# A change to a kernel

A Trainium2 kernel in Tile for eight cores. Each change is traced through the code before it is run; then its result is given, and at the end why.

## The inputs

From the reference program:

~~~python
kernel_name = 'mk_seq_preln_d1_jaxref_r8_403096'
~~~

The reference program's inputs, by name, type and shape, before any split over the cores:

~~~text
L0_attn_inputs: bfloat16 [8, 1024, 128]
L0_attn_ln_gamma: bfloat16 [128]
L0_attn_ln_beta: bfloat16 [128]
L0_attn_Wq: bfloat16 [16, 16]
L0_attn_bq: bfloat16 [16]
L0_attn_Wk: bfloat16 [16, 16]
L0_attn_bk: bfloat16 [16]
L0_attn_Wv: bfloat16 [16, 16]
L0_attn_bv: bfloat16 [16]
L0_attn_Wp: bfloat16 [16, 16]
L0_attn_u_bias: bfloat16 [8, 16]
L0_attn_v_bias: bfloat16 [8, 16]
L0_attn_Wo: bfloat16 [128, 128]
L0_attn_bo: bfloat16 [128]
L0_ffn_Wr1: bfloat16 [128, 64]
L0_ffn_br1: bfloat16 [64]
L0_ffn_ln_scale: bfloat16 [64]
L0_ffn_ln_bias: bfloat16 [64]
L0_ffn_Wr2: bfloat16 [64, 8]
L0_ffn_br2: bfloat16 [8]
L0_ffn_W1: bfloat16 [8, 128, 1024]
L0_ffn_b1: bfloat16 [8, 1024]
L0_ffn_W2: bfloat16 [8, 512, 128]
L0_ffn_b2: bfloat16 [8, 128]
~~~

## The kernel

This version passes the check below.

~~~python
import math
import numpy as np
import concourse.bass as bass
import concourse.tile as tile
from concourse import mybir
BF = mybir.dt.bfloat16
F32 = mybir.dt.float32
AF = mybir.ActivationFunctionType
OP = mybir.AluOpType
AX = mybir.AxisListType
S, E, H, DH, NT = 1024, 128, 8, 16, 8
NEX, FF = 8, 512
ISC = 1.0 / math.sqrt(128.0)
NPRE = 0
BOUND2 = 64.0 * 75.0 * 75.0
def input_shard_spec():
    return {"L0_attn_inputs": (("core_a", "core_b", "hbm"), None, None)}
def _consts():
    import ml_dtypes
    bf = ml_dtypes.bfloat16
    p = np.arange(128)
    h, c = p // 16, p % 16
    ident = np.eye(128)
    bd = (h[:, None] == h[None, :]).astype(float)
    P0 = np.zeros((128, 2, 128))
    P1 = np.zeros((128, 2, 128))
    P2 = np.zeros((128, 2, 128))
    for i in range(128):
        g, hl = divmod(h[i], 4)
        P0[i, g, 32 * hl + c[i]] = 1
        P1[i, g, 32 * hl + 16 + c[i]] = 1
        if c[i] % 2 == 1:
            P2[i, g, 32 * hl + 16 + c[i] - 1] = -1
        else:
            P2[i, g, 32 * hl + 16 + c[i] + 1] = 1
    selE = np.zeros((128, 4))
    for r in range(128):
        if r % 32 < 16:
            selE[r, r // 32] = 1
    emask = np.ones((128, 64))
    emask[127, 56:64] = 0
    sel8 = np.zeros((128, 8))
    sel8[p, h] = 1
    rep = np.zeros((128, 128))
    rep[c, p] = 1
    small = np.concatenate(
        [ident, bd, rep, P1.reshape(128, 256), P2.reshape(128, 256),
         -P2.reshape(128, 256), P0.reshape(128, 256), selE, emask, sel8], axis=1)
    offs = {}
    o = 0
    for n, w in [("ident", 128), ("bd", 128), ("rep", 128), ("P1", 256), ("P2", 256), ("P2n", 256), ("P0", 256),
                 ("selE", 4), ("emask", 64), ("sel8", 8)]:
        offs[n] = (o, w)
        o += w
    div = np.exp(np.arange(0, E, 2, dtype=np.float32) * np.float32(-math.log(10000.0) / E)).astype(np.float64)
    w = div[p // 2]
    n = np.arange(1026)
    C = np.cos(w[:, None] * n)
    Sn = np.sin(w[:, None] * n)
    PE = np.where((p % 2 == 0)[:, None], Sn, C)[:, :1024]
    trig = np.stack([C[:, 1023::-1], Sn[:, 1023::-1], C[:, 1:1025], Sn[:, 1:1025], PE])
    return small.astype(bf), offs, trig.astype(bf), ident.astype(np.float32)
def kernel(tc, ins, outs):
    nc = tc.nc
    out = outs[0][:, :, :]
    I = {k.replace("L0_attn_", "a_").replace("L0_ffn_", "f_"): v[(slice(None),) * len(v.shape)] for k, v in ins.items()}
    V, A, G, T, SY = nc.vector, nc.scalar, nc.gpsimd, nc.tensor, nc.sync
    small_np, offs, trig_np, id32_np = _consts()
    small_d = nc.inline_tensor(small_np, name="csmall")
    trig_d = nc.inline_tensor(trig_np, name="ctrig")
    id32_d = nc.inline_tensor(id32_np, name="cid32")
    from contextlib import ExitStack
    with ExitStack() as ctx:
        pool = ctx.enter_context(tc.sbuf_pool(name="pers", bufs=1))
        ps = ctx.enter_context(tc.psum_pool(name="ps", bufs=1))
        def sc(shape, dt=F32):
            return ps.tile(shape, dt, name="sc", tag="sc", bufs=3)
        def acc(shape, dt=F32):
            return ps.tile(shape, dt, name="acc", tag="acc", bufs=1)
        def cxt(shape, dt=F32):
            return ps.tile(shape, dt, name="cx", tag="cx", bufs=1)
        def t_(shape, dt, name):
            return pool.tile(shape, dt, name=name, tag=name)
        work = ctx.enter_context(tc.sbuf_pool(name="work", bufs=1))
        manual = ExitStack()
        manual.enter_context(tc.manual_schedule())
        x_sb = t_([128, NT, E], BF, "x_sb")
        xv = I["a_inputs"][0].rearrange("(h p t) e -> h p t e", h=2, p=128)
        cs = t_([128, small_np.shape[1]], BF, "cs")
        ws = t_([16, 4, 16], BF, "ws")
        rows = t_([6, 128], BF, "rows")
        eps = t_([128, 4], F32, "eps")
        G.memset(eps[:, 0:1], 1e-10)
        G.memset(eps[:, 1:2], 1.0)
        for hf in range(2):
            SY.dma_start(out=x_sb[:, 4 * hf:4 * hf + 4], in_=xv[hf])
        for i, k in ((3, "Wp"), (0, "Wq"), (1, "Wk"), (2, "Wv")):
            G.dma_start(out=ws[:, i], in_=I["a_" + k][:, :])
        SY.dma_start(out=cs[:, 0:384], in_=small_d[:, 0:384])
        junk = t_([128, 8], F32, "junk")
        A.activation(out=junk[:, 0:1], in_=eps[:, 1:2], func=AF.Sqrt)
        for i, k in enumerate(["ln_gamma", "ln_beta"]):
            SY.dma_start(out=rows[i:i + 1, :], in_=I["a_" + k].unsqueeze(0))
        for i, k in enumerate(["bq", "bk"]):
            A.dma_start(out=rows[4 + i:5 + i, :].rearrange("o (h d) -> o h d", h=8), in_=I["a_" + k].unsqueeze(0).unsqueeze(0).broadcast_to([1, 8, 16]))
        for i, k in enumerate(["u_bias", "v_bias"]):
            SY.dma_start(out=rows[2 + i:3 + i, :], in_=I["a_" + k].rearrange("h d -> (h d)").unsqueeze(0))
        trigs = [work.tile([128, 1024], BF, name="trig%d" % i, tag="gg", bufs=4) for i in range(4)] + [t_([128, 1024], BF, "trig4")]
        SY.dma_start(out=trigs[2][:], in_=trig_d[2])
        SY.dma_start(out=trigs[3][:], in_=trig_d[3])
        SY.dma_start(out=cs[:, 384:], in_=small_d[:, 384:])
        for i in (4, 0, 1):
            SY.dma_start(out=trigs[i][:], in_=trig_d[i])
        def con(n):
            o, w = offs[n]
            return cs[:, o:o + w]
        bvb = t_([128, 16], BF, "bvb")
        SY.dma_start(out=bvb[:], in_=I["a_bv"].partition_broadcast(128))
        bob = t_([128, 128], BF, "bob")
        SY.dma_start(out=bob[:], in_=I["a_bo"].partition_broadcast(128))
        big = pool.tile([128, 16384], BF, name="w1r", tag="big", bufs=1)
        w1 = big[:, 0:8192].rearrange("p (e f) -> p e f", e=NEX)
        SY.dma_start(out=w1, in_=I["f_W1"].rearrange("e d f -> d e f"))
        w1c = big[:, 8192:16384].rearrange("p (e f) -> p e f", e=NEX)
        SY.dma_start(out=w1c, in_=I["f_W1"][:, 0, :].partition_broadcast(128))
        wo = t_([128, 128], BF, "wo")
        SY.dma_start(out=wo[:], in_=I["a_Wo"][:, :])
        id32 = t_([128, 128], F32, "id32")
        SY.dma_start(out=id32[:], in_=id32_d[:, :])
        rb = t_([128, 64], BF, "rb")
        SY.dma_start(out=rb[:], in_=I["f_br1"].partition_broadcast(128))
        lncb = t_([128, 2], BF, "lncb")
        for i, k in enumerate(["ln_scale", "ln_bias"]):
            SY.dma_start(out=lncb[:, i:i + 1], in_=I["f_" + k].unsqueeze(1).unsqueeze(0).broadcast_to([2, 64, 1]))
        br2b = t_([128, 8], BF, "br2b")
        SY.dma_start(out=br2b[:], in_=I["f_br2"].partition_broadcast(128))
        wr1 = t_([128, 64], BF, "wr1")
        SY.dma_start(out=wr1[:], in_=I["f_Wr1"][:, :])
        wr2b = t_([128, 8], BF, "wr2b")
        for i in range(2):
            SY.dma_start(out=wr2b[64 * i:64 * i + 64, :], in_=I["f_Wr2"][:, :])
        b2s = t_([8, 128], BF, "b2s")
        SY.dma_start(out=b2s[:], in_=I["f_b2"][:, :])
        w2 = t_([128, NEX, 4, 128], BF, "w2")
        SY.dma_start(out=w2[:], in_=I["f_W2"].rearrange("e (c f) d -> f e c d", f=128))
        ident = con("ident")
        bd3 = con("bd").rearrange("p (h d) -> p h d", h=8)
        st0 = t_([128, NT, 6], F32, "st0")
        mv0 = t_([128, NT, 2], F32, "mv0")
        r0 = t_([128, NT], F32, "r0")
        nb0 = t_([128, NT], F32, "nb0")
        z = work.tile([128, 2048], BF, name="zq", tag="gT", bufs=3)[:, 0:1024].rearrange("p (t e) -> p t e", t=NT)
        xnT = t_([128, 1032], BF, "xnT")
        colf = t_([128, 8], F32, "colf")
        colb = t_([128, 3], BF, "colb")
        wbd = t_([128, 4, 8, 16], BF, "wbd")
        wpad = t_([128, 2, 8, 32], BF, "wpad")
        wrep = t_([128, 4, 16], BF, "wrep")
        wT = t_([128, 2, 128], BF, "wT")
        wqp = t_([128, 128], BF, "wqp")
        a = t_([128, 1032], BF, "a")
        tCA, tSA, tCB, tSB = [work.tile([128, 1032], BF, name=n, tag=n, bufs=1) for n in ("tCA", "tSA", "tCB", "tSB")]
        QA = t_([128, 2, 1024], BF, "QA")
        QB = t_([128, 2, 1024], BF, "QB")
        K = t_([128, 2, 1032], BF, "K")
        pbias = t_([128, 2, 2], F32, "pbias")
        Vt = t_([128, NT, 8, 32], BF, "Vt")
        Vs = t_([128, NT, 8, 16], BF, "Vs")
        Vd = pool.tile([128, 2, NT, 8, 32], BF, name="Vd", tag="wbc1", bufs=1)
        G.memset(wpad[:], 0.0)
        G.memset(xnT[:, 1024:1032], 0.0)
        G.memset(a[:, 1024:1032], 0.0)
        G.memset(tCB[:, 1024:1032], 0.0)
        G.memset(tSB[:, 1024:1032], 0.0)
        G.memset(K[:, :, 1024:1032], 0.0)
        G.memset(Vt[:, 0:3], 0.0)
        def ln_stats(src, t0, t1, st, mv):
            for t in range(t0, t1):
                V.bn_stats(out=st[:, t, :], in_=src[:, t, :])
            for t in range(t0, t1):
                V.bn_aggr(out=mv[:, t, :], in_=st[:, t, :])
        wr_ps = acc([128, 64])
        T.matmul(wr_ps[:], lhsT=con("rep")[0:16, :], rhs=ws[:].rearrange("p w d -> p (w d)"), start=True, stop=True)
        rw_ps = sc([128, 6], BF)
        T.transpose(rw_ps[:], rows[:], ident[0:6, 0:6])
        def sqrt_r0(hf):
            ts = slice(4 * hf, 4 * hf + 4)
            A.activation(out=r0[:, ts], in_=mv0[:, ts, 1], func=AF.Sqrt, scale=1.0 + 1e-5, bias=eps[:, 0:1])
        def scale_z(hf):
            ts = slice(4 * hf, 4 * hf + 4)
            V.reciprocal(out=r0[:, ts], in_=r0[:, ts])
            V.scalar_tensor_tensor(out=nb0[:, ts], in0=mv0[:, ts, 0], scalar=-1.0, in1=r0[:, ts], op0=OP.mult, op1=OP.mult)
            for t in range(4 * hf + 3, 4 * hf + 4):
                A.activation(out=z[:, t], in_=x_sb[:, t], func=AF.Identity, scale=r0[:, t:t + 1], bias=nb0[:, t:t + 1])
            for t in range(4 * hf, 4 * hf + 3):
                V.tensor_scalar(out=z[:, t], in0=x_sb[:, t], scalar1=mv0[:, t, 0:1], scalar2=r0[:, t:t + 1], op0=OP.subtract, op1=OP.mult)
        def trans_z(hf):
            zp = sc([128, 4, 128], BF)
            for t in range(4):
                T.transpose(zp[:, t], z[:, 4 * hf + t], ident)
            dst = xnT[:, 512 * hf:512 * hf + 512].rearrange("e (p t) -> e t p", t=4)
            if hf == 0:
                A.activation(out=dst, in_=zp[:], func=AF.Identity, scale=colf[:, 0:1], bias=colf[:, 1:2])
            else:
                V.tensor_scalar(out=dst, in0=zp[:], scalar1=colf[:, 0:1], scalar2=colf[:, 1:2], op0=OP.mult, op1=OP.add)
        ln_stats(x_sb, 0, 4, st0, mv0)
        sqrt_r0(0)
        ln_stats(x_sb, 4, 8, st0, mv0)
        A.activation(out=wrep[:], in_=wr_ps[:].rearrange("p (w d) -> p w d", w=4), func=AF.Copy)
        sqrt_r0(1)
        for dst, i in ((wbd[:, 3], 3), (wbd[:, 0], 0), (wpad[:, 0, :, 0:16], 0), (wpad[:, 1, :, 0:16], 1), (wbd[:, 2], 2)):
            G.tensor_tensor(out=dst, in0=bd3, in1=wrep[:, i, :].unsqueeze(1).broadcast_to([128, 8, 16]), op=OP.mult)
        G.memset(Vt[:, 3:8], 0.0)
        G.memset(Vd[64:128, 0], 0.0)
        G.memset(Vd[0:64, 1], 0.0)
        G.memset(Vt[:, :, :, 16:17], 1.0)
        scale_z(0)
        scale_z(1)
        V.tensor_copy(out=colf[:, 0:6], in_=rw_ps[:])
        V.tensor_tensor(out=colb[:, 2:3], in0=colf[:, 4:5], in1=colf[:, 3:4], op=OP.add)
        V.tensor_tensor(out=colb[:, 0:1], in0=colf[:, 4:5], in1=colf[:, 2:3], op=OP.add)
        V.tensor_copy(out=colb[:, 1:2], in_=colf[:, 5:6])
        wT_ps = sc([128, 2, 128], BF)
        for i in range(2):
            T.transpose(wT_ps[:, i], wbd[:, 3 - 3 * i].rearrange("p h d -> p (h d)"), ident)
        A.activation(out=wT[:], in_=wT_ps[:], func=AF.Copy)
        trans_z(0)
        wqp_ps = acc([128, 129])
        T.matmul(wqp_ps[:, 0:128], lhsT=wT[:, 1], rhs=wT[:, 0], start=True, stop=True, skip_group_check=True)
        T.matmul(wqp_ps[:, 128:129], lhsT=wT[:, 0], rhs=colb[:, 2:3], start=False, stop=True, skip_group_check=True)
        V.tensor_copy(out=wqp[:], in_=wqp_ps[:, 0:128])
        V.tensor_copy(out=colf[:, 7:8], in_=wqp_ps[:, 128:129])
        trans_z(1)
        H2 = [slice(0, 512), slice(512, 1024)]
        def P(n, g):
            return con(n)[:, 128 * g:128 * g + 128]
        def wg(i, g):
            return wpad[:, i, 4 * g:4 * g + 4].rearrange("p h d -> p (h d)")
        def projA(hf):
            ap_ = sc([128, 512])
            T.matmul(ap_[:], lhsT=wqp[:], rhs=xnT[:, H2[hf]], start=True, stop=True)
            A.activation(out=a[:, H2[hf]], in_=ap_[:], func=AF.Identity, bias=colf[:, 7:8])
        def mulB(sl):
            V.tensor_tensor(out=tCB[:, sl], in0=a[:, sl], in1=trigs[2][:, sl], op=OP.mult)
            V.tensor_tensor(out=tSB[:, sl], in0=a[:, sl], in1=trigs[3][:, sl], op=OP.mult)
        def mulA(hf):
            sl = H2[hf]
            G.tensor_tensor(out=tCA[:, sl], in0=a[:, sl], in1=trigs[0][:, sl], op=OP.mult)
            G.tensor_tensor(out=tSA[:, sl], in0=a[:, sl], in1=trigs[1][:, sl], op=OP.mult)
        def projK(g, hf, al=acc):
            sl = H2[hf]
            kp = al([128, 512])
            T.matmul(kp[:], lhsT=wg(1, g), rhs=xnT[:, sl], start=True, stop=False)
            T.matmul(kp[:], lhsT=P("P1", g), rhs=trigs[4][:, sl], start=False, stop=True)
            V.tensor_scalar(out=K[:, g, sl], in0=kp[:], scalar1=pbias[:, g, 1:2], scalar2=None, op0=OP.add)
        def projQ(g, A_, hf, al=acc):
            sl = H2[hf]
            qp = al([128, 512])
            rs = sl if A_ else slice(512 * hf + 1, 512 * hf + 513)
            T.matmul(qp[:], lhsT=wg(0, g), rhs=xnT[:, sl], start=True, stop=False)
            T.matmul(qp[:], lhsT=P("P1", g), rhs=(tCA if A_ else tCB)[:, rs], start=False, stop=False)
            T.matmul(qp[:], lhsT=P("P2" if A_ else "P2n", g), rhs=(tSA if A_ else tSB)[:, rs], start=False, stop=True)
            dst = (QA if A_ else QB)[:, g, sl]
            if al is acc:
                V.tensor_scalar(out=dst, in0=qp[:], scalar1=pbias[:, g, 0:1], scalar2=None, op0=OP.add)
            else:
                A.activation(out=dst, in_=qp[:], func=AF.Identity, bias=pbias[:, g, 0:1])
        projA(0)
        projA(1)
        A.activation(out=junk[:, 1:2], in_=a[:, 1023:1024], func=AF.Exp)
        mulA(0)
        pb_ps = acc([128, 2, 2])
        for g in range(2):
            T.matmul(pb_ps[:, g, :], lhsT=P("P0", g), rhs=colb[:, 0:2], start=(g == 0), stop=True, skip_group_check=True)
        mulB(H2[0])
        V.tensor_copy(out=pbias[:], in_=pb_ps[:])
        mulB(slice(512, 520))
        projK(0, 1, sc)
        projQ(0, False, 0, sc)
        projK(0, 0)
        mulA(1)
        wv = wbd[:, 2].rearrange("p h d -> p (h d)")
        bv4 = bvb[:].unsqueeze(1).broadcast_to([128, 32, 16])
        def copyV(hf):
            for h_ in range(2):
                r = slice(64 * h_, 64 * h_ + 64)
                V.tensor_copy(out=Vd[r, h_, 4 * hf:4 * hf + 4], in_=Vt[r, 4 * hf:4 * hf + 4])
        def projV(s, hfs=(0, 1)):
            for hf in hfs:
                vp = acc([128, 4, 128])
                for t in range(4):
                    if s == 0:
                        cl = xnT[:, 512 * hf + 128 * t:512 * hf + 128 * t + 128]
                    else:
                        cl = xnT[:, 512 * hf + t + 1:512 * hf + t + 510:4]
                    T.matmul(vp[:, t], lhsT=cl, rhs=wv, start=(t == 0), stop=True, skip_group_check=True)
                dst = Vt[:, 4 * hf:4 * hf + 4, :, 0:16] if s == 0 else Vs[:, 4 * hf:4 * hf + 4]
                V.tensor_tensor(out=dst.rearrange("p t h d -> p (t h) d"), in0=vp[:].rearrange("p t (h d) -> p (t h) d", h=8), in1=bv4, op=OP.add)
        prod = t_([128, 2, 1024], BF, "prod")
        zt = t_([128, 128], BF, "zt")
        G.memset(zt[:], 0.0)
        def keep_warm(cx, n):
            for _ in range(n):
                T.matmul(cx[:], lhsT=zt[:], rhs=cs[:, 0:512], start=False, stop=False, skip_group_check=True)
        Es = t_([128, NT, 8], F32, "Es")
        xbo = t_([128, NT, 128], F32, "xbo")
        x2 = t_([128, NT, 128], F32, "x2")
        sdp = {}
        def sd_prod(g):
            V.tensor_tensor(out=prod[:, g], in0=QA[:, g], in1=K[:, g, 1:1025], op=OP.mult)
        def sd_mm():
            ep = acc([128, NT, 8])
            sdp[0] = ep
            for t in range(NT):
                o = 512 * (t // 4) + t % 4
                for g in range(2):
                    T.matmul(ep[:, t, 4 * g:4 * g + 4], lhsT=prod[:, g, o:o + 509:4], rhs=con("selE"), start=(t == 0 and g == 0), stop=True, skip_group_check=True)
            A.activation(out=Es[:], in_=ep[:], func=AF.Exp, scale=ISC)
        def sd_mask():
            V.tensor_tensor(out=Es[:], in0=Es[:], in1=con("emask").rearrange("p (t h) -> p t h", t=NT), op=OP.mult)
        sqt = {}
        sqs = {}
        nrm = t_([128, 4], F32, "nrm")
        nr1 = t_([1, 4], F32, "nr1")
        flag = t_([1, 1], mybir.dt.int32, "flag")
        def bound_sq(i):
            src = [a[:, 0:1024], QA[:, 0], QA[:, 1], K[:, 0, 0:1024], K[:, 1, 0:1024]][i]
            if i // 2 not in sqt:
                sqt[i // 2] = work.tile([128, 2048], BF, name="sq", tag="gT", bufs=3)
            sqs[i] = sqt[i // 2][:, 1024 * (i % 2):1024 * (i % 2) + 1024]
            V.tensor_tensor(out=sqs[i], in0=src, in1=src, op=OP.mult)
        bps = {}
        def bound_mm():
            bp = acc([128, 3, 8, 8])
            for t in range(NT):
                for i in range(5):
                    o = ((i + 1) // 2, 4 * ((i + 1) % 2)) if i else (0, 0)
                    w = 4 if i else 8
                    T.matmul(bp[:, o[0], t, o[1]:o[1] + w], lhsT=sqs[i][:, 128 * t:128 * t + 128], rhs=con("selE") if i else con("sel8"),
                             start=(t == 0 and i == 0), stop=True, skip_group_check=True)
            V.tensor_reduce(out=nrm[:, 0:3], in_=bp[:].rearrange("p i t h -> p i (t h)"), op=OP.max, axis=AX.X)
        def bound_fin():
            np_ = acc([1, 3, 128])
            for i in range(3):
                T.transpose(np_[:, i], nrm[:, i:i + 1], id32[:])
            V.tensor_reduce(out=nr1[:, 0:3], in_=np_[:], op=OP.max, axis=AX.X)
            V.tensor_tensor(out=nr1[:, 1:2], in0=nr1[:, 1:2], in1=nr1[:, 2:3], op=OP.mult)
            V.scalar_tensor_tensor(out=nr1[:, 3:4], in0=nr1[:, 0:1], scalar=8.0, in1=nr1[:, 1:2], op0=OP.mult, op1=OP.add)
            V.tensor_scalar(out=flag[:], in0=nr1[:, 3:4], scalar1=BOUND2, scalar2=None, op0=OP.is_le)
        w1p = t_([128, NEX, 2 * FF], BF, "w1p")
        def prep_w1(e, j):
            sl_ = slice(512 * j, 512 * j + 512)
            G.tensor_tensor(out=w1p[:, e, sl_], in0=w1[:, e, sl_], in1=w1c[:, e, sl_], op=OP.subtract)
            if j == 1:
                SY.dma_start(out=w1p[0:1, e], in_=I["f_b1"][e:e + 1, :])
        def segs_of(qf, kt):
            d = kt - 4 * qf
            if d < 0:
                return [(0, 128, QA, 0, 512)]
            if d > 3:
                return [(0, 128, QB, 0, 512)]
            b = 128 * d
            sg = [(0, 64, QB, 0, b)] if d else []
            return sg + [(64, 64, QB, 0, b + 64), (0, 64, QA, b, 512 - b), (64, 64, QA, b + 64, 448 - b)]
        pts = {}
        def score_mm(qf, g, kt):
            q0 = 512 * qf
            sps = {pr: sc([128, 2, 512]) for pr in range(2)}
            seen = set()
            for k0, kn, Qx, qo, w in segs_of(qf, kt):
                for pr in range(2):
                    for j in range(2):
                        rr = slice(64 * pr + 32 * j, 64 * pr + 32 * j + 32)
                        T.matmul(sps[pr][k0:k0 + kn, j, qo:qo + w], lhsT=K[rr, g, 128 * kt + k0:128 * kt + k0 + kn], rhs=Qx[rr, g, q0 + qo:q0 + qo + w],
                                 start=k0 not in seen, stop=True, skip_group_check=True)
                seen.add(k0)
            return sps
        def score_exp(qf, g, kt, pr, sp):
            pt_ = work.tile([128, 1032], BF, name="pt", tag="pt", bufs=8)
            pt = pt_[:, 0:1024].rearrange("p (j q) -> p j q", j=2)
            A.activation(out=pt, in_=sp[:], func=AF.Exp, scale=ISC)
            d = kt - 4 * qf
            qc = 128 * d - 1
            if 0 <= qc < 512:
                G.memset(pt[0:1, :, qc:qc + 1], 0.0)
            if 0 <= d < 4:
                for h_ in range(2):
                    bl = pt[64 * h_:64 * h_ + 64, :, 128 * d + 64 * h_:128 * d + 64 * h_ + 64]
                    G.affine_select(out=bl, in_=bl, pattern=[[0, 2], [1, 64]], compare_op=OP.is_ge, fill=0.0, base=0, channel_multiplier=-1)
                G.memset(pt[64:65, :, 128 * d + 63:128 * d + 64], 0.0)
            pts[qf, g, kt, 2 * pr] = pt[:, 0]
            pts[qf, g, kt, 2 * pr + 1] = pt[:, 1]
        def diag_mm(qf, g, pr):
            sx = sc([128, 2, 512])
            for t in range(4):
                for h_ in range(2):
                    for j in range(2):
                        rr = slice(64 * pr + 32 * j, 64 * pr + 32 * j + 32)
                        o = 512 * qf + 128 * t + 64 * h_
                        T.matmul(sx[64 * h_:64 * h_ + 64, j, 64 * t:64 * t + 64], lhsT=K[rr, g, o:o + 64], rhs=QB[rr, g, o:o + 64], start=(t == 0), stop=True, skip_group_check=True)
            return sx
        def diag_exp(qf, g, pr, sx):
            pt = work.tile([128, 2, 256], BF, name="ptd", tag="ptd", bufs=4)
            A.activation(out=pt[:], in_=sx[:, :, 0:256], func=AF.Exp, scale=ISC)
            for h_ in range(2):
                bl = pt[64 * h_:64 * h_ + 64].rearrange("p j (t q) -> p (j t) q", t=4)
                G.affine_select(out=bl, in_=bl, pattern=[[0, 8], [-1, 64]], compare_op=OP.is_ge, fill=0.0, base=-2, channel_multiplier=1)
            for j in range(2):
                pts[qf, g, "d", 2 * pr + j] = pt[:, j]
        cxs = {}
        cTs = {}
        def pv(qf, g, u, first, last):
            if first:
                cxs[qf, g] = cxt([128, 512])
            cx = cxs[qf, g]
            if u == "d":
                sgl = [(Vd[:, h_, 4 * qf + t], 64 * t, 128 * t + 64 * h_, 64) for t in range(4) for h_ in range(2)]
            else:
                sgl = [(Vt[:, u], 0, 0, 512)]
            for si, (vt, po, qo, w) in enumerate(sgl):
                for hl in range(4):
                    T.matmul(cx[32 * hl:32 * hl + 32, qo:qo + w], lhsT=vt[:, 4 * g + hl, :], rhs=pts[qf, g, u, hl][:, po:po + w],
                             start=(first and si == 0), stop=last, skip_group_check=True)
            if last:
                if g == 0:
                    cTs[qf] = work.tile([128, 2, 512], BF, name="cT", tag="cT", bufs=2)
                V.tensor_copy(out=cTs[qf][:, g], in_=cx[:])
        def copy(hf, out, in_):
            if hf:
                A.activation(out=out, in_=in_, func=AF.Copy)
            else:
                V.tensor_copy(out=out, in_=in_)
        cnT = [t_([128, 4, 128], BF, "cnT%d" % i) for i in range(2)]
        evs = [t_([128, 4, 8, 16], F32, "ev%d" % i) for i in range(2)]
        def sd_ev(qf):
            ts = slice(4 * qf, 4 * qf + 4)
            ev = evs[qf]
            G.tensor_tensor(out=ev[:].rearrange("p t h d -> p (t h) d"), in0=Vs[:, ts].rearrange("p t h d -> p (t h) d"),
                            in1=Es[:, ts].rearrange("p t h -> p (t h)").unsqueeze(2).broadcast_to([128, 32, 16]), op=OP.mult)
        def post_a(qf):
            for _ in post_ag(qf):
                pass
        def post_ag(qf):
            cT = cTs[qf]
            ts = slice(4 * qf, 4 * qf + 4)
            ev = evs[qf]
            ctp = acc([128, 4, 8, 32], BF)
            for t in range(4):
                for g in range(2):
                    T.transpose(ctp[:, t, 4 * g:4 * g + 4].rearrange("p h d -> p (h d)"), cT[:, g, t:t + 509:4], ident)
            den = work.tile([128, 4, 8], F32, name="den", tag="den", bufs=2)
            V.tensor_tensor(out=den[:], in0=ctp[:, :, :, 16], in1=Es[:, ts], op=OP.add)
            V.reciprocal(out=den[:], in_=den[:])
            V.tensor_tensor(out=ev[:].rearrange("p t h d -> p (t h) d"), in0=ctp[:, :, :, 0:16].rearrange("p t h d -> p (t h) d"),
                            in1=ev[:].rearrange("p t h d -> p (t h) d"), op=OP.add)
            cn = work.tile([128, 4, 128], BF, name="cn", tag="cn", bufs=2)
            V.tensor_tensor(out=cn[:].rearrange("p t (h d) -> p (t h) d", h=8), in0=ev[:].rearrange("p t h d -> p (t h) d"),
                            in1=den[:].rearrange("p t h -> p (t h)").unsqueeze(2).broadcast_to([128, 32, 16]), op=OP.mult)
            yield
            cnp = acc([128, 4, 128], BF)
            for t in range(4):
                T.transpose(cnp[:, t], cn[:, t], ident)
            copy(qf, cnT[qf][:], cnp[:])
        mhalf = t_([128, 64], F32, "mhalf")
        G.memset(mhalf[:], -0.5)
        wr1f = t_([128, 64], F32, "wr1f")
        wr2 = t_([128, 2, 8], F32, "wr2")
        wr2g = t_([128, 2, 8], F32, "wr2g")
        lnc = t_([128, 2], F32, "lnc")
        def late_prep():
            V.tensor_copy(out=wr1f[:], in_=wr1[:])
            V.memset(wr2[:], 0.0)
            for i in range(2):
                V.tensor_scalar(out=wr2[64 * i:64 * i + 64, i], in0=wr2b[64 * i:64 * i + 64, :], scalar1=0.5, scalar2=None, op0=OP.mult)
            V.tensor_scalar(out=wr2g[:], in0=wr2[:], scalar1=2.0, scalar2=None, op0=OP.mult)
            V.tensor_copy(out=lnc[:], in_=lncb[:])
        zT1 = [t_([128, 512], BF, "zT1_%d" % i) for i in range(2)]
        wTs = [t_([8, 512], BF, "wTs_%d" % i) for i in range(2)]
        wdr = [nc.dram_tensor("wdr%d" % i, [8, 512], BF) for i in range(2)]
        wbc = [t_([128, 8, 512], BF, "wbc0"), None]
        def rt(n, shape, dt=F32):
            return work.tile(shape, dt, name=n, tag=n, bufs=1)
        def rsqrt4(dst, src, e):
            V.tensor_scalar(out=dst, in0=src, scalar1=e, scalar2=None, op0=OP.add)
            G.tensor_tensor(out=dst, in0=dst, in1=mhalf[:, 0:4], op=OP.pow)
        def post_b(hf):
            ts = slice(4 * hf, 4 * hf + 4)
            op_ = acc([128, 4, 128])
            for t in range(4):
                T.matmul(op_[:, t], lhsT=cnT[hf][:, t], rhs=wo[:], start=(t == 0), stop=True, skip_group_check=True)
            V.tensor_tensor(out=x2[:, ts], in0=op_[:], in1=xbo[:, ts], op=OP.add)
        def router(hf):
            for _ in router_g(hf):
                pass
        def router_g(hf):
            st2, mv2, r2 = rt("st2", [128, 4, 6]), rt("mv2", [128, 4, 2]), rt("r2", [128, 4])
            z2 = rt("z2", [128, 4, 128])
            xh = x2[:, 4 * hf:4 * hf + 4]
            ln_stats(xh, 0, 4, st2, mv2)
            rsqrt4(r2[:], mv2[:, :, 1], 1e-5)
            yield
            for t in range(4):
                V.tensor_scalar(out=z2[:, t], in0=xh[:, t], scalar1=mv2[:, t, 0:1], scalar2=r2[:, t:t + 1], op0=OP.subtract, op1=OP.mult)
            yield
            zp = acc([128, 4, 128])
            for t in range(4):
                T.transpose(zp[:, t], z2[:, t], id32[:])
            zf = rt("zf", [128, 4, 128])
            copy(hf, zf[:], zp[:])
            V.tensor_copy(out=zT1[hf][:], in_=zf[:].rearrange("p a b -> p (a b)"))
            G.memset(zT1[hf][0:1, :], 1.0)
            yield
            hp = acc([128, 4, 64])
            for t in range(4):
                T.matmul(hp[:, t], lhsT=zf[:, t], rhs=wr1f[:], start=(t == 0), stop=True, skip_group_check=True)
            hs = rt("hs", [128, 4, 64])
            V.tensor_tensor(out=hs[:], in0=hp[:], in1=rb[:].unsqueeze(1).broadcast_to([128, 4, 64]), op=OP.add)
            st3, mv3, r3 = rt("st3", [128, 4, 6]), rt("mv3", [128, 4, 2]), rt("r3", [128, 4])
            ln_stats(hs, 0, 4, st3, mv3)
            rsqrt4(r3[:], mv3[:, :, 1], 1e-6)
            yield
            for t in range(4):
                V.tensor_scalar(out=hs[:, t], in0=hs[:, t], scalar1=mv3[:, t, 0:1], scalar2=r3[:, t:t + 1], op0=OP.subtract, op1=OP.mult)
            yield
            gp = acc([128, 2, 128])
            for t in range(2):
                T.transpose(gp[:, t], hs[:, 2 * t:2 * t + 2].rearrange("p a b -> p (a b)"), id32[:])
            gTr = rt("gTr", [128, 2, 128])
            if hf:
                A.activation(out=gTr[:], in_=gp[:], func=AF.Gelu_apprx_tanh, scale=lnc[:, 0:1], bias=lnc[:, 1:2])
            else:
                h3 = rt("h3", [128, 2, 128])
                V.tensor_scalar(out=gTr[:], in0=gp[:], scalar1=lnc[:, 0:1], scalar2=lnc[:, 1:2], op0=OP.mult, op1=OP.add)
                V.tensor_tensor(out=h3[:], in0=gTr[:], in1=gTr[:], op=OP.mult)
                V.tensor_scalar(out=h3[:], in0=h3[:], scalar1=0.7978845608028654 * 0.044715, scalar2=0.7978845608028654, op0=OP.mult, op1=OP.add)
                V.tensor_tensor(out=h3[:], in0=h3[:], in1=gTr[:], op=OP.mult)
                yield
                A.activation(out=h3[:], in_=h3[:], func=AF.Tanh)
                yield
                V.scalar_tensor_tensor(out=gTr[:], in0=h3[:], scalar=1.0, in1=gTr[:], op0=OP.add, op1=OP.mult)
            yield
            lp = acc([128, 4, 8])
            for t in range(2):
                T.matmul(lp[:, 2 * t:2 * t + 2], lhsT=gTr[:, t], rhs=(wr2g if hf else wr2)[:], start=(t == 0), stop=True, skip_group_check=True)
            lg, top = rt("lg", [128, 4, 8]), rt("top", [128, 4, 8])
            V.tensor_tensor(out=lg[:], in0=lp[:], in1=br2b[:].unsqueeze(1).broadcast_to([128, 4, 8]), op=OP.add)
            for t in range(4):
                V.max(out=top[:, t], in_=lg[:, t])
            dm = rt("dm", [128, 4, 2])
            V.tensor_tensor(out=dm[:, :, 0], in0=top[:, :, 0], in1=top[:, :, 1], op=OP.subtract)
            yield
            A.activation(out=dm[:, :, 0], in_=dm[:, :, 0], func=AF.Tanh, scale=0.5)
            yield
            V.tensor_scalar(out=dm[:, :, 1], in0=dm[:, :, 0], scalar1=-0.5, scalar2=0.5, op0=OP.mult, op1=OP.add)
            V.tensor_scalar(out=dm[:, :, 0], in0=dm[:, :, 0], scalar1=0.5, scalar2=0.5, op0=OP.mult, op1=OP.add)
            m1, m2 = rt("m1", [128, 4, 8]), rt("m2", [128, 4, 8])
            for m, k in ((m1, 0), (m2, 1)):
                V.tensor_tensor(out=m[:], in0=lg[:], in1=top[:, :, k:k + 1].broadcast_to([128, 4, 8]), op=OP.is_equal)
                V.tensor_tensor(out=m[:], in0=m[:], in1=dm[:, :, k:k + 1].broadcast_to([128, 4, 8]), op=OP.mult)
            V.tensor_tensor(out=m1[:], in0=m1[:], in1=m2[:], op=OP.add)
            yield
            wp_ = acc([8, 4, 128])
            for t in range(4):
                T.transpose(wp_[:, t], m1[:, t], id32[:])
            copy(hf, wTs[hf][:], wp_[:].rearrange("p a b -> p (a b)"))
            SY.dma_start(out=wdr[hf][:, :], in_=wTs[hf][:])
            for e0, e1 in ((0, 2), (2, 8)):
                SY.dma_start(out=wbc[hf][:, e0:e1], in_=wdr[hf][e0:e1, :].partition_broadcast(128))
        ze = {}
        groups = [(0, 0, 512), (1, 0, 256), (1, 256, 128), (1, 384, 128)]
        def gate(gi, e):
            hf, c0, w = groups[gi]
            z = work.tile([128, 512], BF, name="ze", tag="ze", bufs=5)[:, 0:w]
            if e < (1, 3, 0, 0)[gi]:
                gp = acc([128, 512])
                T.matmul(gp[:, 0:w], lhsT=ident[0:8, e:e + 1].broadcast_to([8, 128]), rhs=wTs[hf][:, c0:c0 + w], start=True, stop=True)
                V.tensor_tensor(out=z, in0=gp[:, 0:w], in1=zT1[hf][:, c0:c0 + w], op=OP.mult)
            else:
                G.tensor_tensor(out=z, in0=wbc[hf][:, e, c0:c0 + w], in1=zT1[hf][:, c0:c0 + w], op=OP.mult)
            ze[gi, e] = z
        hxt = pool.tile([128, 16384], BF, name="hx", tag="big", bufs=1)
        hx = hxt[:, 0:8192].rearrange("p (e c q) -> p e c q", e=4, c=4)
        def pre(e, c):
            xp = acc([128, 512])
            T.matmul(xp[:], lhsT=w1p[:, e, 512 + 128 * c:640 + 128 * c], rhs=zT1[0][:], start=True, stop=True)
            V.tensor_copy(out=hx[:, e, c], in_=xp[:])
        ys = {}
        def second(gi, e, gT):
            hf, c0, w = groups[gi]
            for t in range(w // 128):
                for c in range(4):
                    T.matmul(ys[gi][:, t], lhsT=gT[:, c, 128 * t:128 * t + 128], rhs=w2[:, e, c], start=False, stop=(e == NEX - 1 and c == 3), skip_group_check=True)
        def begin(gi):
            hf, c0, w = groups[gi]
            ys[gi] = (acc if gi == 2 else cxt)([128, w // 128, 128])
            for t in range(w // 128):
                T.matmul(ys[gi][:, t], lhsT=wTs[hf][:, c0 + 128 * t:c0 + 128 * t + 128], rhs=b2s[:], start=(t == 0), stop=False, skip_group_check=True)
        def expert(gi, e, mid):
            hf, c0, w = groups[gi]
            n = min(1024 // w, 4)
            if (gi, e) not in ze:
                gate(gi, e)
            if w > 128:
                gT = work.tile([128, 2048], BF, name="gT", tag="gT", bufs=3)[:, 0:4 * w]
            else:
                gT = work.tile([128, 2, 256], BF, name="gTs", tag="ptd", bufs=4)[:].rearrange("p a b -> p (a b)")
            gT = gT.rearrange("p (c q) -> p c q", c=4)
            for cc in range(4 // n):
                both = sc([128, 2, 512]) if w == 128 else None
                def first(j0, rhs):
                    xg = both[:, 0 if j0 else 1] if both is not None else sc([128, 1024])[:]
                    for j in range(n):
                        c = n * cc + j
                        T.matmul(xg[:, w * j:w * j + w], lhsT=w1p[:, e, j0 + 128 * c:j0 + 128 * c + 128], rhs=rhs, start=(w * j % 512 == 0), stop=True, skip_group_check=True)
                    return xg
                if gi == 0 and e < NPRE:
                    xg = hx[:, e, n * cc:n * cc + n].rearrange("p c q -> p (c q)")
                else:
                    xg = first(512, zT1[hf][:, c0:c0 + w])
                gg = work.tile([128, 1024], BF, name="gg", tag="gg", bufs=4)
                gg = gg[:, 0:n * w]
                xl = first(0, ze[gi, e]) if both is not None else None
                A.activation(out=gg, in_=xg, func=AF.Gelu_apprx_tanh)
                if xl is None:
                    xl = first(0, ze[gi, e])
                if gi == 0 and cc == 1:
                    xb = work.tile([128, 1032], BF, name="xb", tag="pt", bufs=8)[:, 0:1024]
                    A.activation(out=xb, in_=xl, func=AF.Copy)
                    xl = xb
                mid(cc)
                V.tensor_tensor(out=gT[:, n * cc:n * cc + n].rearrange("p c q -> p (c q)"), in0=xl, in1=gg, op=OP.mult)
            return gT
        mine = t_([128, NT * 128], BF, "mine")
        every = [hxt[:, 8192 + 8 * 512 * hf + 8 * c0:8192 + 8 * 512 * hf + 8 * c0 + 8 * w].rearrange("p (r f) -> p r f", r=8) for hf, c0, w in groups]
        def finish(gi):
            hf, c0, w = groups[gi]
            sl = slice(512 * hf + c0, 512 * hf + c0 + w)
            t0, t1 = c0 // 128, (c0 + w) // 128
            V.tensor_tensor(out=mine[:, sl].rearrange("p (t e) -> p t e", e=128), in0=ys[gi][:], in1=x2[:, 4 * hf + t0:4 * hf + t1], op=OP.add)
            with tc.collective(replica_groups=[list(range(8))], shared_outs=[every[gi]], sems=1) as cc:
                (recv,) = cc.sems
                cc.remote_dma_broadcast_einops(every[gi], mine[:, sl], remote_sem=recv, repeat="R p f -> S p R f")
                cc.wait_inc(recv, 16, acquire=[every[gi]])
            SY.dma_start(out=out.rearrange("r (h p t) e -> h p r t e", h=2, p=128)[hf][:, :, t0:t1].rearrange("p r t e -> p r (t e)"), in_=every[gi])
        units = []
        for qf in range(2):
            for g in range(2):
                kts = [4, 5, 6, 7, 0, 1, 2, 3] if qf == 0 else [0, 1, 2, 3, 4, 5, 6, 7]
                for i, kt in enumerate(kts):
                    units.append((qf, g, kt, i))
        if True:
            w1l = [(prep_w1, (i // 2, i % 2)) for i in range(16)]
            def xbo_():
                G.tensor_tensor(out=xbo[:], in0=x_sb[:], in1=bob[:].unsqueeze(1).broadcast_to([128, NT, 128]), op=OP.add)
            half0 = {0: (projQ, (0, True, 0)), 1: (projV, (0, (1,))), 2: (projV, (0, (0,))), 3: (projK, (1, 1)), 4: (projQ, (1, False, 0)), 5: (projK, (1, 0)),
                     6: (projQ, (1, True, 0)), 7: (projQ, (0, True, 1)), 8: (projQ, (1, True, 1)), 9: (projQ, (0, False, 1)), 10: (projQ, (1, False, 1)),
                     11: (projV, (1, (0,))), 12: (projV, (1, (1,))), 13: (sd_mm, ()), 14: (bound_mm, ()), 16: (bound_fin, ())}
            dve0 = {4: (copyV, (0,)), 18: (copyV, (1,)), 1: (mulB, (slice(520, 1024),)), 2: (xbo_, ()), 3: (bound_sq, (0,)), 6: (bound_sq, (3,)), 7: (sd_prod, (0,)), 8: (bound_sq, (1,)),
                    9: (bound_sq, (4,)), 10: (sd_prod, (1,)), 11: (bound_sq, (2,)), 12: (late_prep, ()), 14: (sd_mask, ()), 15: (sd_ev, (0,)), 20: (sd_ev, (1,))}
            pre_l = [(e, c) for e in range(NPRE) for c in range(4)]
            def stage0():
                yield from post_ag(0)
                yield
                post_b(0)
                yield from router_g(0)
            chain = None
            zready = wready = False
            steps = 0
            pend = []
            for n, (qf, g, kt, i) in enumerate(units):
                sps = score_mm(qf, g, kt)
                for pr in range(2):
                    score_exp(qf, g, kt, pr, sps[pr])
                if i in (2, 5):
                    diag_exp(qf, g, i // 4, diag_mm(qf, g, i // 4))
                while len(pend) > 1:
                    pv(*pend.pop(0))
                if n >= 28:
                    keep_warm(cxs[qf, g], 2)
                pend.append((qf, g, kt, i == 0, False))
                if i == 7:
                    pend.insert(len(pend) - 1, (qf, g, "d", False, False))
                    pend[-1] = (qf, g, kt, False, True)
                if n == 18:
                    chain = stage0()
                if chain is not None and next(chain, "end") == "end":
                    chain = None
                    wready = True
                if 4 <= n and w1l:
                    f, args = w1l.pop(0)
                    f(*args)
                for d in (half0, dve0):
                    if n in d:
                        f, args = d.pop(n)
                        f(*args)
                if n >= 24:
                    for _ in range(-(-len(pre_l) // (32 - n))):
                        if pre_l:
                            pre(*pre_l.pop(0))
            while pend:
                pv(*pend.pop(0))
            for a_ in pre_l:
                pre(*a_)
            if chain is not None:
                for _ in chain:
                    pass
            assert not half0 and not dve0 and not w1l
        manual.close()
        rv = nc.values_load(flag[0:1, 0:1], min_val=0, max_val=1)
        with tc.If(rv < 1, label="rowmax"):
            MM = hxt[:, 0:2048].bitcast(mybir.dt.int16)
            DD = hxt[:, 2048:4096].bitcast(mybir.dt.int16)
            G.memset(MM, 1)
            G.memset(DD, 0)
            G.affine_select(out=MM, in_=MM, pattern=[[1, 2048]], compare_op=OP.is_gt, fill=0, base=-1024, channel_multiplier=-1)
            G.affine_select(out=DD, in_=DD, pattern=[[1, 2048]], compare_op=OP.not_equal, fill=1, base=-1025, channel_multiplier=-1)
            cnf = hxt[:, 4096:6144]
            G.memset(cnf, 0.0)
            G.memset(cnf.rearrange("p (t h d) -> p t h d", t=8, h=8)[:, :, :, 16:17], 1.0)
            G.memset(Es[:], 0.0)
            pb = hxt[:, 6144:7168]
            pT = hxt[:, 7168:8192].rearrange("p (k q) -> p k q", k=8)
            km = hxt[:, 8192:9216]
            hm = t_([128, 4], F32, "hm")
            mx = t_([128, 4], F32, "mx")
            sSt = work.tile([128, 2048], BF, name="sS", tag="gT", bufs=3)
            sS = sSt[:].bitcast(F32)
            QAf, QBf, Kf, prodf = [v[:].rearrange("p g q -> p (g q)") for v in (QA, QB, K, prod)]
            Vf = Vt[:].rearrange("p t h d -> p t (h d)")
            V.tensor_reduce(out=hm[:], in_=con("ident").rearrange("p (h d) -> p h d", h=4), op=OP.add, axis=AX.X)
            with tc.For_i(0, 2, 1) as g:
                with tc.For_i(0, 4, 1) as hl:
                    V.tensor_scalar(out=km, in0=Kf[:, bass.ds(g * 1032, 1024)], scalar1=hm[:, bass.ds(hl, 1)], scalar2=None, op0=OP.mult)
                    with tc.For_i(0, 8, 1) as qt:
                        cp = acc([128, 4])
                        T.matmul(cp[:], lhsT=prodf[:, bass.ds(g * 1024 + qt * 128, 128)], rhs=con("selE"), start=True, stop=True)
                        sA, sB = sc([128, 1024]), sc([128, 1024])
                        for tl, Qx in ((sA, QAf), (sB, QBf)):
                            for sl in H2:
                                T.matmul(tl[:, sl], lhsT=Qx[:, bass.ds(g * 1024 + qt * 128, 128)], rhs=km[:, sl], start=True, stop=True)
                        V.tensor_copy(out=mx[:, 2:3], in_=cp[:, bass.ds(hl, 1)])
                        V.tensor_copy(out=sS, in_=sA[:])
                        V.copy_predicated(out=sS, mask=MM[:, bass.ds(1024 - qt * 128, 1024)], data=sB[:])
                        V.copy_predicated(out=sS, mask=DD[:, bass.ds(1024 - qt * 128, 1024)], data=mx[:, 2:3].broadcast_to([128, 1024]))
                        V.tensor_reduce(out=mx[:, 0:1], in_=sS, op=OP.max, axis=AX.X)
                        V.tensor_scalar(out=mx[:, 0:1], in0=mx[:, 0:1], scalar1=-ISC, scalar2=None, op0=OP.mult)
                        A.activation(out=pb, in_=sS, func=AF.Exp, scale=ISC, bias=mx[:, 0:1], accum_out=mx[:, 1:2])
                        V.reciprocal(out=mx[:, 1:2], in_=mx[:, 1:2])
                        pp = acc([128, 8, 128], BF)
                        for kt in range(8):
                            T.transpose(pp[:, kt], pb[:, 128 * kt:128 * kt + 128], ident)
                        V.tensor_copy(out=pT, in_=pp[:])
                        co = acc([128, 16])
                        for kt in range(8):
                            T.matmul(co[:], lhsT=pT[:, kt], rhs=Vf[:, kt, bass.ds(g * 128 + hl * 32, 16)], start=(kt == 0), stop=(kt == 7))
                        V.tensor_scalar(out=cnf[:, bass.ds(qt * 256 + g * 128 + hl * 32, 16)], in0=co[:], scalar1=mx[:, 1:2], scalar2=None, op0=OP.mult)
            for hf in range(2):
                cp2 = acc([128, 2, 4, 128], BF)
                for g in range(2):
                    for t in range(4):
                        o = 256 * (4 * hf + t) + 128 * g
                        T.transpose(cp2[:, g, t], cnf[:, o:o + 128], ident)
                V.tensor_copy(out=cTs[hf][:].rearrange("p g q -> p (g q)"), in_=cp2[:].rearrange("p g t q -> p (g t q)"))
            sd_ev(0)
            sd_ev(1)
            post_a(0)
            post_b(0)
            router(0)
            for e in range(NPRE):
                for c in range(4):
                    pre(e, c)
        manual.enter_context(tc.manual_schedule())
        A.activation(out=junk[0:1, 3:4], in_=cTs[1][0:1, 0, 0:1], func=AF.Gelu_apprx_tanh)
        def stage1():
            yield from post_ag(1)
            yield
            post_b(1)
            yield from router_g(1)
        wbc[1] = pool.tile([128, 8, 512], BF, name="wbc1", tag="wbc1", bufs=1)
        chain = stage1()
        prev = []
        todo = [(gi, e) for gi in range(len(groups)) for e in range(NEX)]
        def flush():
            p = prev.pop(0)
            if p[1] == 0:
                begin(p[0])
            second(*p)
            if p[1] == NEX - 1:
                finish(p[0])
        for k, (gi, e) in enumerate(todo):
            if gi == 1 and e == 0:
                for _ in chain:
                    pass
            def mid(cc):
                for d in (1, 2):
                    if cc == 0 and k + d < len(todo) and (todo[k + d][0] > 0) == (gi > 0) and todo[k + d] not in ze and (d == 1 or (gi == 0 and e) or gi > 1 or (gi == 1 and e > 0)):
                        gate(*todo[k + d])
                if gi == 0 and (e or cc):
                    next(chain, None)
            gT = expert(gi, e, mid)
            while len(prev) > (0, 1, 3, 3)[gi]:
                flush()
            prev.append((gi, e, gT))
        while prev:
            flush()
        manual.close()
~~~

## The check

Each version is built for the chip and then run in the instruction-level simulator with its race detector on. The run must end, and the outputs must be finite and agree with the reference within bounds. A version can fail by a data race, a semaphore race, a deadlock, NaN or inf, wrong values, a read of memory that it has not written, or a refusal by the build. The simulator fills memory that was never written with NaN and refuses most reads of bytes that still belong to an earlier tile. Tile gives a tile its slot at its first write; tiles of one tag take their slots in the order in which the code first writes them, while other ready work may be reordered; a deadlock over slots is found when the kernel is built.

## Change 1, to the kernel above

~~~diff
--- before.py
+++ after.py
@@ -413,13 +413,15 @@
             if first:
                 cxs[qf, g] = cxt([128, 512])
             cx = cxs[qf, g]
-            if u == "d":
+            hls = range(4)
+            if u in ("d0", "d1"):
+                hls = range(2 * int(u[1]), 2 * int(u[1]) + 2)
                 sgl = [(Vd[:, h_, 4 * qf + t], 64 * t, 128 * t + 64 * h_, 64) for t in range(4) for h_ in range(2)]
             else:
                 sgl = [(Vt[:, u], 0, 0, 512)]
             for si, (vt, po, qo, w) in enumerate(sgl):
-                for hl in range(4):
-                    T.matmul(cx[32 * hl:32 * hl + 32, qo:qo + w], lhsT=vt[:, 4 * g + hl, :], rhs=pts[qf, g, u, hl][:, po:po + w],
+                for hl in hls:
+                    T.matmul(cx[32 * hl:32 * hl + 32, qo:qo + w], lhsT=vt[:, 4 * g + hl, :], rhs=pts[qf, g, u[0] if hls != range(4) else u, hl][:, po:po + w],
                              start=(first and si == 0), stop=last, skip_group_check=True)
             if last:
                 if g == 0:
@@ -655,7 +657,7 @@
             half0 = {0: (projQ, (0, True, 0)), 1: (projV, (0, (1,))), 2: (projV, (0, (0,))), 3: (projK, (1, 1)), 4: (projQ, (1, False, 0)), 5: (projK, (1, 0)),
                      6: (projQ, (1, True, 0)), 7: (projQ, (0, True, 1)), 8: (projQ, (1, True, 1)), 9: (projQ, (0, False, 1)), 10: (projQ, (1, False, 1)),
                      11: (projV, (1, (0,))), 12: (projV, (1, (1,))), 13: (sd_mm, ()), 14: (bound_mm, ()), 16: (bound_fin, ())}
-            dve0 = {4: (copyV, (0,)), 18: (copyV, (1,)), 1: (mulB, (slice(520, 1024),)), 2: (xbo_, ()), 3: (bound_sq, (0,)), 6: (bound_sq, (3,)), 7: (sd_prod, (0,)), 8: (bound_sq, (1,)),
+            dve0 = {3: (copyV, (0,)), 18: (copyV, (1,)), 1: (mulB, (slice(520, 1024),)), 2: (xbo_, ()), 4: (bound_sq, (0,)), 6: (bound_sq, (3,)), 7: (sd_prod, (0,)), 8: (bound_sq, (1,)),
                     9: (bound_sq, (4,)), 10: (sd_prod, (1,)), 11: (bound_sq, (2,)), 12: (late_prep, ()), 14: (sd_mask, ()), 15: (sd_ev, (0,)), 20: (sd_ev, (1,))}
             pre_l = [(e, c) for e in range(NPRE) for c in range(4)]
             def stage0():
@@ -678,8 +680,9 @@
                 if n >= 28:
                     keep_warm(cxs[qf, g], 2)
                 pend.append((qf, g, kt, i == 0, False))
+                if i in (4, 7):
+                    pv(qf, g, "d%d" % (i // 5), False, False)
                 if i == 7:
-                    pend.insert(len(pend) - 1, (qf, g, "d", False, False))
                     pend[-1] = (qf, g, kt, False, True)
                 if n == 18:
                     chain = stage0()
~~~

### Trace

1. The diff, hunk by hunk.
- `pv`: the single unit `"d"` becomes `"d0"` and `"d1"`. `hls` selects two of the four 32-partition rows of `cx`. The `pts` key uses `u[0]` for the halves. It touches the `cx` bank (tag `cx`, bufs=1), `Vd`, and the `ptd` tiles.
- `dve0`: `copyV(0)` moves from n=4 to n=3, and `bound_sq(0)` from n=3 to n=4. It touches `Vd`, `Vt`, `a`, and the tag `gT`.
- Unit loop: at i=4 and i=7 `pv` is called at once with `"d0"` or `"d1"`. The insertion of `"d"` into `pend` is gone.

2. Are names and indices right in `pv`? For an integer `u`, `u in ("d0", "d1")` is False, `hls` stays `range(4)`, the comparison `hls != range(4)` is False, and the key is `u`. For `"d0"`, `hls = range(0, 2)`, which differs from `range(4)`, so the key is `"d"` with hl 0 and 1. For `"d1"`, `hls = range(2, 4)`, with hl 2 and 3. The conditional expression sits inside a subscript tuple and covers only its third element. `"d%d" % (i // 5)` gives 4//5=0 and 7//5=1, so both strings are the two expected ones.

3. Who writes `pts[qf, g, "d", hl]` before each read? `if i in (2, 5): diag_exp(qf, g, i // 4, ...)` gives pr=0 at i=2 and pr=1 at i=5. `pts[qf, g, "d", 2 * pr + j]` therefore holds hl 0,1 from i=2 and hl 2,3 from i=5. The reads are at i=4 (hl 0,1) and i=7 (hl 2,3). Both entries exist, and the tiles have been written by `A.activation` and then `G.affine_select` earlier in program order. Tile tracks these accesses as reads after writes, so PE waits on the Pool writes.

4. Does `cx` exist and carry started bits when `"d0"` arrives? Trace of `pend` for the first group: n=0 leaves [0]; n=1 leaves [0,1]; n=2 pops 0 (`first` True, allocating `cxt`) and leaves [1,2]; n=3 pops 1; n=4 pops 2, leaves [3], appends 4, then calls `pv(0, 0, "d0", ...)`. At that point units 0, 1 and 2 have been issued. Unit 0 used `start=(first and si == 0)` for each of the four 32-partition quadrants at width 512, so every column's bit is set. The diagonal matmuls have `start=False` and add. The Trainium skill's PSUM page says a `first_mm` clears only the bank on the quadrants written, and that a matmul without it accumulates where the bit is set. Matmuls also complete in program order, so no `start` of this group falls after a diagonal addition.

5. Could `"d0"` of a later group land in the previous group's `cx`? At n=7 `pend` ends as [6, 7 last]. n=8 pops 6, leaving [7 last, 8]. n=9 pops 7 last, which performs the copy into `cTs`, leaving [8, 9]. n=10 pops 8, allocating the new `cx`. n=12 issues `"d0"` for (0,1), and `cxs[qf, g]` is keyed by group. Two units after the group's start have already been added. The single slot is taken only after the `V.tensor_copy` of the old one, as before.

6. Is `"d1"` issued before the closing unit of its group? At n=7 it is issued directly, then `pend[-1] = (qf, g, kt, False, True)` is popped only at n=9. For the last group, n=31 issues `"d1"` and the tail `while pend` pops 30, then 31 with `last`. The copy to `cTs` therefore includes both halves. Each group's diagonal sum has 8 segments × 2 hl × 2 halves = 32 matmuls, equal to the former 8 × 4. No term is lost or doubled.

7. Is `Vd` written before `"d0"`? The call at n=4 precedes the `for d in (half0, dve0)` loop of n=4, so `copyV(0)` left at 4 would come too late in program order. It is now at key 3, run at the end of n=3. It copies `Vt[r, 0:4]`; those planes are filled by `projV(0, (0,))` at n=2 (hf=0 writes `Vt[:, 0:4, :, 0:16]`), with the ones column and zeros set by the Pool memsets earlier. The other halves of `Vd` are zeroed by `G.memset(Vd[64:128, 0], 0.0)` and `G.memset(Vd[0:64, 1], 0.0)`. So `Vd[:, h_, 0..3]` is complete in all 128 partitions and 32 columns.

8. The same question for qf=1: `copyV(1)` runs at n=18, and the first `"d0"` with qf=1 is at unit 16+4=20. `projV(0, (1,))` was at n=1. The group (0,1) uses `Vd` planes 0 to 3 already written, at n=12 and n=15. This closes.

9. Moving `bound_sq(0)`: the dictionary now has keys 3 and 4 once each, so no entry is overwritten and the assert that `dve0` is empty still holds. Its first write of `sqt[0]` is at n=4, `sqt[1]` at n=6, `sqt[2]` at n=9: the same order in tag `gT` with three slots, the first of which `z` held until `trans_z`. The source `a` is untouched later, and `bound_mm` at n=14 reads all five.

10. Slots and waits. `ptd` has 4 buffers, and each group writes 2. With earlier reads, at most one diagonal tile of a group is live, the first released at i=4 and the second at i=7, fewer than before. `pt` has 8: at n `score_exp` writes two while at most units n-1 and n-2 remain, six in total.

11. Can the in-order queues cycle? PE at n=4 waits for Pool's masks of n=2 and VectorE's `copyV(0)` of n=3. The VectorE work before it is the `projV` addition at n=2 and the `projK(1, 1)` evacuation at n=3, whose PE matmuls precede n=4's. ScalarE's exponentials of n=2 need scores issued earlier. All waits point backwards in program order, so no cycle forms.

12. Downstream users: `stage0` starts at n=18 and needs `cTs[0]`. Unit 15, last of (0,1), is popped at n=17, after n=15 issued `"d1"`. `keep_warm` from n=28 adds zero products to a live `cx`: its unit 24 was popped at n=26. `Vd` shares tag `wbc1` with `wbc[1]`, whose first write is after the loop, so its release covers all the new readers.

13. Weighing: names, flags, sums, slot counts and producer order all close. The riskiest new access is the read of `Vd` by `"d0"` at n=4, closed by `3: (copyV, (0,))`, which follows `projV(0, (0,))` at n=2. The second is the read of the `pr=0` tile before the `pr=1` tile exists, closed by `hls` limiting hl to 0 and 1. The forecast is that the version passes with the same sums in another order.

Verdict before the run: it passes the check (chance of passing: 95 in 100).

### Result

The version passed the check.

## Why change 1 passed

A near version read memory that it had not written, or went out of bounds:

~~~text
concourse.bass_interp.WorkerFailure: Worker process crashed during simulation: 1 (exit code 1), 2 (exit code 1), 3 (exit code 1), 4 (exit code 1), 5 (exit code 1), 6 (exit code 1), 7 (exit code 1), 8 (exit code 1)
Worker 1 raised RuntimeError: Attempt to read data for sbuf tensor Vd_189 (id: 53) accessed memory that's partially uninitialized
(The other workers' errors are in this exception's `raised`, and on stderr.)
~~~

From that version to this one:

~~~diff
--- before.py
+++ after.py
@@ -658,5 +658,5 @@
                      6: (projQ, (1, True, 0)), 7: (projQ, (0, True, 1)), 8: (projQ, (1, True, 1)), 9: (projQ, (0, False, 1)), 10: (projQ, (1, False, 1)),
                      11: (projV, (1, (0,))), 12: (projV, (1, (1,))), 13: (sd_mm, ()), 14: (bound_mm, ()), 16: (bound_fin, ())}
-            dve0 = {4: (copyV, (0,)), 18: (copyV, (1,)), 1: (mulB, (slice(520, 1024),)), 2: (xbo_, ()), 3: (bound_sq, (0,)), 6: (bound_sq, (3,)), 7: (sd_prod, (0,)), 8: (bound_sq, (1,)),
+            dve0 = {3: (copyV, (0,)), 18: (copyV, (1,)), 1: (mulB, (slice(520, 1024),)), 2: (xbo_, ()), 4: (bound_sq, (0,)), 6: (bound_sq, (3,)), 7: (sd_prod, (0,)), 8: (bound_sq, (1,)),
                     9: (bound_sq, (4,)), 10: (sd_prod, (1,)), 11: (bound_sq, (2,)), 12: (late_prep, ()), 14: (sd_mask, ()), 15: (sd_ev, (0,)), 20: (sd_ev, (1,))}
             pre_l = [(e, c) for e in range(NPRE) for c in range(4)]
~~~

The weakest place is the read of `Vd` at n=4. `pv(qf, g, "d%d" % (i // 5), False, False)` now runs at i=4, inside the loop body and ahead of `for d in (half0, dve0)`. A `copyV(0)` kept at key 4 would therefore be written after the matmuls that read `Vd[:, h_, 0..3]`. Before the change the diagonal unit left `pend` at n=8, so key 4 was early enough.

The near version had exactly `4: (copyV, (0,))`, and its run stopped with "Attempt to read data for sbuf tensor Vd_189 ... partially uninitialized". The message names the tensor but not the instruction; the reader is likely the first `"d0"` matmul. "Partially" fits: `G.memset(Vd[64:128, 0], 0.0)` and `G.memset(Vd[0:64, 1], 0.0)` had filled one half of each plane, and `copyV` writes the other.

`3: (copyV, (0,))` puts the copy after `projV(0, (0,))` at n=2 and before the n=4 read. The deciding rule comes from the code's order and the message: a dependency is taken from a write traced earlier, so a later write cannot feed the read. The tiles in `pts` are safe because `hls` limits `"d0"` to hl 0 and 1, written at i=2. Behaviour on a chip: not run.

The trace in hindsight. The forecast was right. Step 7 decided it: it saw that "the call at n=4 precedes the `for d in (half0, dve0)` loop of n=4, so `copyV(0)` left at 4 would come too late", which is the near version's failure. Recounted: `pend` pops unit 0 at n=2 and unit 2 at n=4; 8 × 2 × 2 = 32 matmuls match 8 × 4; `pt` needs 6 of 8 tiles. The pass settles, for the simulator, the early accumulation of step 4 and the absence of a cycle in step 11. No step rested on left-out lines.

To carry over. When a consumer is moved from a delayed queue to an immediate call in an unrolled loop, recheck where in the same trip its producer is traced; a producer at the same loop index can come after the read.
